# A change to a kernel

A Trainium2 kernel in raw Bass. Each change is traced through the code before it is run; then its result is given, and at the end why.

## The inputs

From the reference program:

~~~python
kernel_name = 'mk_xattn_ffn_d4_seqx_r8_9ecff3'
~~~

The reference program's inputs, by name, type and shape:

~~~text
x: float32 [16, 64, 128]
ctx_1024: float32 [16, 64, 128]
fside_1x16xSxS2_0: float32 [1, 16, 64, 64]
mask_BxS2_if0: int32 [16, 64]
mask_Bx1xSxS2_ik1: int32 [16, 1, 64, 64]
L0_xattn_Wq: float32 [128, 128]
L0_xattn_bq: float32 [128]
L0_xattn_Wk: float32 [128, 128]
L0_xattn_bk: float32 [128]
L0_xattn_Wv: float32 [128, 128]
L0_xattn_bv: float32 [128]
L0_xattn_Wo: float32 [128, 128]
L0_xattn_bo: float32 [128]
L0_ffn_gate_w: float32 [128, 8]
L0_ffn_gate_b: float32 [8]
L0_ffn_rw1: float32 [8, 128, 256]
L0_ffn_rb1: float32 [8, 256]
L0_ffn_rw2: float32 [8, 128, 256]
L0_ffn_rb2: float32 [8, 256]
L0_ffn_rw3: float32 [8, 256, 128]
L0_ffn_rb3: float32 [8, 128]
L0_ffn_sw1: float32 [2, 128, 256]
L0_ffn_sb1: float32 [2, 256]
L0_ffn_sw2: float32 [2, 128, 256]
L0_ffn_sb2: float32 [2, 256]
L0_ffn_sw3: float32 [2, 256, 128]
L0_ffn_sb3: float32 [2, 128]
L1_xattn_wqg: float32 [128]
L1_xattn_bqg: float32 [128]
L1_xattn_wkg: float32 [128]
L1_xattn_bkg: float32 [128]
L1_xattn_wvg: float32 [128]
L1_xattn_bvg: float32 [128]
L1_xattn_wql: float32 [128]
L1_xattn_bql: float32 [128]
L1_xattn_wkl: float32 [128]
L1_xattn_bkl: float32 [128]
L1_xattn_wvl: float32 [128]
L1_xattn_bvl: float32 [128]
L1_xattn_wp: float32 [128]
L1_xattn_bp: float32 [128]
L1_ffn_weight_q: int8 [128, 128]
L1_ffn_weight_scale: float32 [128]
L1_ffn_bias: float32 [128]
L2_xattn_Wk: float32 [128, 128]
L2_xattn_bk: float32 [128]
L2_xattn_Wv: float32 [128, 128]
L2_xattn_bv: float32 [128]
L2_xattn_Wq: float32 [128, 128]
L2_xattn_bq: float32 [128]
L2_xattn_Woff: float32 [80, 128]
L2_xattn_boff: float32 [80]
L2_xattn_Wo: float32 [128, 128]
L2_xattn_bo: float32 [128]
L2_ffn_scores: float32 [512, 8]
L2_ffn_expert_weights: float32 [512, 2]
L2_ffn_expert_indices: int32 [512, 2]
L2_ffn_w1: float32 [8, 128, 512]
L2_ffn_w2: float32 [8, 512, 128]
L2_ffn_bias: float32 [128]
L3_xattn_W_q: float32 [128, 128]
L3_xattn_b_q: float32 [128]
L3_xattn_W_k: float32 [128, 128]
L3_xattn_b_k: float32 [128]
L3_xattn_W_v: float32 [128, 128]
L3_xattn_b_v: float32 [128]
L3_xattn_W_o: float32 [128, 128]
L3_xattn_b_o: float32 [128]
L3_ffn_w_gate: float32 [384, 128]
L3_ffn_w_up: float32 [384, 128]
L3_ffn_w_down: float32 [128, 384]
~~~

## The kernel

This version passes the check below. Parts that the changes do not touch are left out, as marked.

~~~python
from contextlib import ExitStack
import numpy as np
import concourse.bass as bass
from concourse import mybir
P = 128
B, S, D = 16, 64, 128
T = B * S
NT = T // P
H, HD = 16, 8
NK = 5
NE, NSH, TOPK, FH = 8, 2, 2, 256
T2 = 512
# ... lines 13 to 27 left out
NC_EXP = len(COLS)
# ... lines 29 to 31 left out
NQ = NE + NSH
ACT_BLOCKS = (1, 4, 7)
C_ID = 0
# ... lines 35 to 60 left out
        for h2 in range(2):
# ... lines 62 to 75 left out
def over(ap, axis, n):
    wide = ap.unsqueeze(axis)
    shape = list(wide.shape)
    shape[axis] = n
    return wide.broadcast_to(shape)
def build(nc, A, out):
    ctx = ExitStack()
    with ctx:
        def sb(name, shape, dt=F32):
            return ctx.enter_context(nc.sbuf_tensor(name, shape, dt))
        def sem(name):
            return ctx.enter_context(nc.semaphore(name))
        V, G, PE, AC = nc.vector, nc.gpsimd, nc.tensor, nc.scalar
# ... lines 89 to 93 left out
        x_tm = sb("x_tm", [P, NT, D])
        h_tm = sb("h_tm", [P, NT, D])
        h_fm = sb("h_fm", [P, T])
        ctx_fm = sb("ctx_fm", [P, T])
# ... lines 98 to 105 left out
        ps = ctx.enter_context(nc.psum_tensor("ps", [P, 8, 512], F32))
        def row(name):
            return rows[:, ROWS.index(name), :]
        def col(name):
            i = COLS.index(name)
            return cols[:, i:i + 1]
        def mat(name):
            return mats[:, MATS.index(name), :]
        ident = const[:, C_ID:C_ID + P]
        dve_chain, pool_chain = sem("dve_chain"), sem("pool_chain")
        chained = {"dve": 0, "pool": 0}
        def dve_link(ins):
            chained["dve"] += 1
            ins.then_inc(dve_chain, 1)
            V.wait_ge(dve_chain, chained["dve"])
# ... lines 121 to 124 left out
        def pool_link(ins):
            chained["pool"] += 1
            ins.then_inc(pool_chain, 1)
            G.wait_ge(pool_chain, chained["pool"])
        x_in, const_in, ctxf_in, rest_in = [sem("x_in0"), sem("x_in1")], sem("const_in"), sem("ctxf_in"), sem("rest_in")
        cols_in, rows0_in = sem("cols_in"), sem("rows0_in")
        REST = 16 * 11
        moe0_in = sem("moe0_in")
        x_done = sem("x_done")
# ... lines 134 to 140 left out
        block = ctx.enter_context(nc.Block())
        first_mats = 4
        mats0_in = sem("mats0_in")
# ... lines 144 to 164 left out
        def _(act):
            act.dma_start(mats[:, 0:first_mats], A["mats"][:, 0:first_mats]).then_inc(mats0_in, 16)
            act.dma_start(ctx_fm[:], A["ctx_fm"]).then_inc(ctxf_in, 16)
        cleared = sem("cleared")
        TABLE_SET, V4_CLEAR, KV_CLEAR, V4_CLEAR_AGAIN = 1, 2, 3, 4
        table = sb("table", [P, 2])
        @block.gpsimd
        def _(pool):
            G.memset(table[:], 1.0).then_inc(cleared, 1)
            G.memset(v4[:], 0.0).then_inc(cleared, 1)
# ... lines 175 to 177 left out
        n_sub, n_fm = [0], [0]
        stat_ready, std_ready, tr_ready = sem("var"), sem("std"), sem("hT")
        shift_ready, h_first, h_rest = sem("shift"), sem("h_first"), sem("h_rest")
        shift = sb("shift", [P, NT])
        ON_DVE = 5
        def tile_stats(j):
            return V.bn_stats(stats[:, j, :], x_tm[:, j, :])
        def layernorm(feature_major=True, between=None):
# ... lines 186 to 245 left out
        class HalfNorm:
# ... lines 247 to 252 left out
            def moments(self, dve):
                for j in self.tiles:
                    ins = V.bn_aggr(mv[:, j, :], stats[:, j, :])
                dve_link(ins)
                V.tensor_scalar(rstd[:, self.cols], mv[:, self.cols, 1], EPS, None, ALU.add).then_inc(half_var, 1)
            def root(self, act):
                AC.activation(table[:, 1:2], table[:, 0:1], ACT.Sqrt)
                act.wait_ge(half_var, self.m + 1)
                AC.activation(rstd[:, self.cols], rstd[:, self.cols], ACT.Sqrt).then_inc(half_std, 1)
            def factors(self, dve):
                dve.wait_ge(half_std, self.m + 1)
                dve_link(V.reciprocal(rstd[:, self.cols], rstd[:, self.cols]))
                V.scalar_tensor_tensor(out=shift[:, self.cols], in0=mv[:, self.cols, 0], scalar=-1.0,
                                       in1=rstd[:, self.cols], op0=ALU.mult, op1=ALU.mult).then_inc(half_shift, 1)
# ... lines 267 to 272 left out
            def apply_on_dve(self, dve, tiles):
                for i in tiles:
                    j = 4 * self.k + i
                    V.tensor_scalar(h_tm[:, j, :], x_tm[:, j, :], mv[:, j, 0:1], rstd[:, j:j + 1],
                                    ALU.subtract, ALU.mult).then_inc(half_h, 1)
            def wait(self, eng):
                eng.wait_ge(half_h, 4 * self.m + 4)
            def turn(self, pe, bank):
                self.wait(pe)
                for i in range(4):
                    ins = PE.transpose(ps[:, bank, P * i:P * i + P], h_tm[:, 4 * self.k + i, :], ident)
                ins.then_inc(half_hT, 1)
            def keep_turned(self, act, bank):
                act.wait_ge(half_hT, self.m + 1)
                AC.activation(h_fm[:, 512 * self.k:512 * self.k + 512], ps[:, bank, :], ACT.Copy).then_inc(half_hfm, 1)
            def wait_turned(self, eng):
                eng.wait_ge(half_hfm, self.m + 1)
        def all_stats(tiles=range(NT)):
            for j in tiles:
                ins = tile_stats(j)
            dve_link(ins)
        def wait_h_tm(eng):
            eng.wait_ge(h_first, n_sub[0])
            eng.wait_ge(h_rest, 2 * n_sub[0])
        def wait_h_fm(eng, half=1):
            eng.wait_ge(hf_ready, 2 * n_fm[0] - 1 + half)
        k_fm = sb("k_fm", [P, T])
        q_fm = sb("q_fm", [P, T])
        o_fm = sb("o_fm", [P, T])
        SCALE = 1.0 / float(np.sqrt(np.float32(HD)))
        kx = kexp[:].rearrange("p (b h k) -> p b h k", b=B, h=4)
        vx = v4[:].rearrange("p (b c m) -> p b c m", b=B, c=8)
        l2buf = sb("l2buf", [P, 8192])
        bqs = sb("bqs", [P, 2])
        wp_twice = sb("wp_twice", [P, 1])
        bias = arena[:, 8192:9216]
        masks = arena[:, 9216:9728].bitcast(I32).rearrange("p (j k) -> p j k", j=NT)
# ... lines 310 to 323 stand in the diff
                nonf = nonf.bitcast(I32)
                for at in range(0, width, step):
                    v = t[:, at:at + step]
# ... lines 327 to 331 left out
            def expand_keys(dve):
                dve.wait_ge(k_sb, 2)
                for k in range(2):
                    src = over(k_fm[:, 512 * k:512 * k + 512].rearrange("p (b k) -> p b k", b=8), 2, 4)
                    hm = over(over(const[:, C_HM:C_HM + 4], 2, S), 1, 8)
                    ins = V.tensor_tensor(kx[:, 8 * k:8 * k + 8], src, hm, ALU.mult)
                ins.then_inc(kx_ready, 1)
# ... lines 339 to 346 stand in the diff
                if half == 1:
                    V.sem_inc(v_sb, 1)
            def guard_keys(dve):
# ... lines 350 to 357 stand in the diff
                    c0 = (par * 2 + h2) * HD
                    for g in range(4):
                        src = vdup[r, g].rearrange("p b (c h d) -> p b c h d", c=4, h=4)[:, :, :, par * 2 + h2, :]
# ... lines 361 to 404 stand in the diff
                      beside_dve=nothing):
            if masked:
                kx_ready, vx_ready, bq_ok, guard = prepared
            else:
                kx_ready, vx_ready, bq_ok, v_sb = prepared
            s = lambda name: sem(f"{layer}_{name}")
# ... lines 411 to 910 left out
        def _(sp):
            for i, name in enumerate(("w_gate", "w_up")):
                sp.dma_start(wn[:, 3 * i:3 * i + 3, :], A[name].rearrange("(c p) i -> p c i", p=P)).then_inc(rest_in, 16)
            sp.dma_start(wn[:, 6:9, :], A["w_down"].rearrange("p (c i) -> p c i", c=3)).then_inc(rest_in, 16)
# ... lines 915 to 925 left out
        def _(pool):
            pool.wait_ge(scales_ok, 1)
            pool_link(G.tensor_tensor(blocks, blocks, over(winv[:], 2, 32), ALU.mult))
            pool_link(G.tensor_scalar(blocks, blocks, MAGIC, -MAGIC, ALU.add, ALU.add))
            G.tensor_tensor(blocks, blocks, over(wsc[:], 2, 32), ALU.mult).then_inc(wq_ok, 1)
        mask_sb = sb("mask_sb", [P, NT, S], I32)
# ... lines 932 to 940 left out
        def _(sp):
            sp.dma_start(wq8[:], A["wq8"]).then_inc(rest_in, 16)
            sp.dma_start(l2buf[:, 0:26 * P], A["picks"]).then_inc(rest_in, 16)
            for b in range(2):
                sp.dma_start(mask_sb[S * b:S * b + S],
                             A["mask"].rearrange("(j b) s -> b j s", b=2)[b].partition_broadcast(S)).then_inc(rest_in, 16)
# ... lines 947 to 1087 left out
            def _(pool):
                for i in range(2):
                    pool.wait_ge(dve_chain, max_marks[i])
                    G.tensor_tensor(at[:, i], at[:, i], over(m32[:, i], 2, 32), ALU.subtract).then_inc(sub_ok, 1)
# ... lines 1092 to 1104 left out
        l3_keys = (sem("L3_k_ps"), sem("L3_k_sb"))
        def int8_linear(n):
# ... lines 1107 to 1175 left out
            def _(act):
                keys_values_l2_blocks(act, (2, 3), 0)
                act.wait_ge(xT_ps, 1)
                AC.activation(xT, ps[:, 4, :].bitcast(BF16), ACT.Copy).then_inc(xT_ok, 1)
# ... lines 1180 to 1184 left out
        def deformable(n):
            s = lambda name: sem(f"def_{name}")
            q_ps, q_sb, qt_ps, qt_ok, qx_ok = s("q_ps"), s("q_sb"), s("qt_ps"), s("qt"), s("qx")
            off_ps, parts_ok, parts1_ok, mv_ps, ix_ok = s("off_ps"), s("parts0"), s("parts1"), s("moved_ps"), s("ix")
            bc_ps, half_ok, ramp_ok, near_ok = s("bc_ps"), s("half"), s("ramp"), s("near")
            smp_ps, smp_ok, turned = s("sampled_ps"), s("sampled"), s("turned")
            cx_ok = s("ctx_sb")
            v_ok, prod_ok, sc_ok, e_ok, p_ok, c_ok, cT_ps, cT_ok, y_ps = (
                s("sv"), s("prod"), s("scores"), s("exp"), s("weights"), s("ctx"), s("ctxT_ps"), s("ctxT"), s("y"))
            off_sb, edge_ps, edge_ok = s("off_sb"), s("edge_ps"), s("edge")
            kvc = kexp[:].rearrange("p (j h m) -> p j h m", j=NT, h=H)
# ... lines 1196 to 1209 stand in the diff
            t1 = [l2buf[:, 6144:6656], spare[:, 512:1024]]
            parts = [v.bitcast(BF16).rearrange("p (i c) -> p i c", i=3) for v in (l2buf[:, 3840:4608], v4[:, 3136:3904])]
            ixm = l2buf[:, 4608:5632].bitcast(BF16).rearrange("p (g c) -> p g c", g=4)
            qx = l2buf[:, 0:2560].rearrange("p (i r c) -> p i r c", i=2, c=16)
# ... lines 1214 to 1220 stand in the diff
                return c in ACT_BLOCKS
            def on_act(m):
                return len(ACT_BLOCKS) * (m // 10) + sum(c <= m % 10 for c in ACT_BLOCKS)
# ... lines 1224 to 1227 left out
            def _(pe):
# ... lines 1229 to 1238 left out
                pe.wait_ge(l3_keys[1], 2)
                for j in range(NT):
                    for b in range(2):
                        c = (j // 2) * 256 + P * b
# ... lines 1243 to 1277 stand in the diff
                AC.activation(warm, const[:, C_BIAS1:C_BIAS1 + 1], ACT.Exp)
                for k in range(2):
                    act.wait_ge(q_ps, k + 1)
                    AC.activation(q_fm[:, 512 * k:512 * k + 512], ps[:, 6 + k, :], ACT.Identity,
                                  bias=col("L2_xattn_bq")).then_inc(q_sb, 1)
                for g in range(2):
                    act.wait_ge(off_ps, g + 1)
                    AC.activation(off[g], ps[:, 2 + g, :], ACT.Identity,
                                  bias=cols[:, NC_EXP + 4 * NQ + g:NC_EXP + 4 * NQ + g + 1]).then_inc(off_sb, 1)
                    if g == 0:
                        for k in range(2):
                            act.wait_ge(l3_keys[0], k + 1)
                            AC.activation(k_fm[:, 512 * k:512 * k + 512], ps[:, k, :], ACT.Identity,
                                          bias=col("L3_xattn_b_k")).then_inc(l3_keys[1], 1)
            def positions(eng, E, link, g, pairs, done):
# ... lines 1293 to 1296 left out
                eng.wait_ge(off_sb, g + 1)
                eng.wait_ge(scales_ok, 2)
# ... lines 1299 to 1314 left out
                link(E.tensor_copy(parts[g][:, 0, c], o))
                link(E.tensor_tensor(t, o, parts[g][:, 0, c], ALU.subtract))
                E.tensor_scalar(o, o, S - 0.5, S + 0.5, ALU.max, ALU.min)
# ... lines 1318 to 1342 stand in the diff
                dve.wait_ge(qt_ps, 1)
                for c in range(4):
                    src = ps[:, c // 2, 256 * (c % 2):256 * (c % 2) + 256].rearrange("p (b h d) -> p h b d", b=2, h=H)
# ... lines 1346 to 1351 stand in the diff
                    hg, half = units[u]
                    m = 10 * u + c
# ... lines 1354 to 1362 left out
                def sample(w):
# ... lines 1364 to 1367 left out
                    if w >= 1:
                        pe.wait_ge(smp_ok, w)
# ... lines 1370 to 1376 left out
                def turn(w):
                    pe.wait_ge(smp_ok, w + 1)
                    if w >= 1:
                        pe.wait_ge(prod_ok, w)
                        pe.wait_ge(v_ok, w)
# ... lines 1382 to 1388 left out
                pe.wait_ge(ix_ok, 1)
# ... lines 1390 to 1392 left out
                for w in range(NW + 2):
                    if w in MOVE_STEPS[1:]:
                        move(pe, MOVE_STEPS.index(w))
                    if w in EDGE_STEPS:
# ... lines 1397 to 1404 stand in the diff
                        turn(w - 2)
                    for c in chunks(w)[3:]:
# ... lines 1407 to 1435 stand in the diff
                    if u >= 2:
                        act.wait_ge(smp_ps, 2 * (u - 1))
                    AC.activation(hat_rows(u, c), ps[:, m % 3, :], ACT.Relu).then_inc(half_ok, 1)
                def other_side(u, c):
                    m = 10 * u + c
                    act.wait_ge(half_ok, on_act(m))
                    AC.activation(hat_rows(u, c), hat_rows(u, c), ACT.Relu, bias=one, scale=-1.0).then_inc(ramp_ok, 1)
                def exponentials(hg):
                    act.wait_ge(sc_ok, hg + 1)
                    AC.activation(sc[:, hg % 2], sc[:, hg % 2], ACT.Exp).then_inc(e_ok, 1)
                def to_sbuf(w):
                    act.wait_ge(smp_ps, w + 1)
                    if w >= 2:
                        act.wait_ge(turned, w - 1)
# ... lines 1450 to 1461 stand in the diff
                for c in ACT_BLOCKS:
                    other_side(0, c)
                for w in range(NW + 2):
# ... lines 1465 to 1479 left out
                    if w % 4 == 2 and w // 4 + 1 < 4:
# ... lines 1481 to 1499 stand in the diff
                    m = 10 * u + c
                    dve.wait_ge(bc_ps, m + 1)
                    if u >= 2:
                        dve.wait_ge(smp_ps, 2 * (u - 1))
                    V.tensor_scalar(hat_rows(u, c), ps[:, m % 3, :], 0.0, 1.0, ALU.max, ALU.min).then_inc(near_ok, 1)
                def hat(u, c):
# ... lines 1506 to 1542 stand in the diff
                for w in range(NW + 2):
                    for c in chunks(w)[:2]:
# ... lines 1545 to 1553 left out
                    if w == 1:
                        wait_h_tm(dve)
                        dve_link(V.tensor_tensor(x_tm[:], x_tm[:], over(row("L2_xattn_bo"), 1, NT), ALU.add))
                    if w % 4 == 1 and w >= 5:
# ... lines 1558 to 1575 stand in the diff
        m2w1 = weights[:, 0:4096].rearrange("p (e f) -> p e f", e=NE)
# ... lines 1577 to 1593 stand in the diff
                    eq = over(idf[:, :, k], 2, NE)
                    ins = V.tensor_tensor(g2[:, :, k, :], eq, over(const[:, C_IOTA:C_IOTA + NE], 1, 4), ALU.is_equal)
                dve_link(ins)
                for k in range(TOPK):
# ... lines 1598 to 1607 stand in the diff
                        dve.wait_ge(y_added, e)
                    for j in range(4):
                        ins = V.scalar_tensor_tensor(out=x_tm[:, j], in0=ps[:, 4 + e % 2, P * j:P * j + P],
# ... lines 1611 to 1615 left out
                for j in range(4):
                    ins = tile_stats(j)
                dve_link(ins)
# ... lines 1619 to 1638 stand in the diff
                                            m2w2[:, e, k, :], start=(k == 0), stop=(k == 3))
                    ins.then_inc(y_ps, 1)
                up(0)
                for e in range(NE):
# ... lines 1643 to 1648 stand in the diff
                    if e >= 2:
                        act.wait_ge(y_ps, e - 1)
# ... lines 1651 to 1655 left out
        def _(sp):
            sp.wait_ge(x_done, 4)
            sp.dma_start(m2w1, A["moe2_w1"]).then_inc(moe2_in, 16)
            sp.dma_start(m2w2, A["moe2_w2"]).then_inc(moe2_in, 16)
            sp.dma_start(idx[:], A["moe2_idx"]).then_inc(moe2_in, 16)
# ... lines 1661 to 1694 stand in the diff
                V.tensor_scalar(tmp, bias, 0.0, 1e4, ALU.max, ALU.min)
# ... lines 1696 to 1700 left out
            if e in (4, 5, 6):
                if e == 6:
                    dve.wait_ge(l3[1], 4)
# ... lines 1704 to 1713 stand in the diff
            s = lambda name: sem(f"ffn3_{name}")
            col_ok, all_ps, scale_ok = s("max_cols"), s("max_all"), s("scale")
            x_ok, mm_ps, gm_ok, g_ok, sig_ok, st_ok, up_ok, gt_ok, o_ok, y_ps = (
                s("x"), s("products"), s("gate_magic"), s("gate"), s("sigmoid"), s("sigmoid_t"), s("up"),
                s("rounded"), s("out"), s("y"))
            banks = (0, 1, 2, 3, 4, 5, 6, 0, 1, 2, 3, 4)
# ... lines 1720 to 1732 left out
            X, GT, UP, GS, OUT = range(5)
# ... lines 1734 to 1736 left out
            def _(pe):
                pe.wait_ge(x_done, n)
                stay_busy(pe, 3, 0)
# ... lines 1740 to 1899 left out
        def _(sp):
            for k in range(2):
                sp.wait_ge(halves_done, k + 1)
                sp.dma_start(out.rearrange("(j p) d -> p j d", p=P)[:, 4 * k:4 * k + 4], x_tm[:, 4 * k:4 * k + 4])\
                    .then_inc(out_done, 16)
            sp.wait_ge(out_done, 32)
# ... lines 1906 to 1957 left out
~~~

## The check

Each version is built for the chip and then run in the instruction-level simulator with its race detector on. The run must end, and the outputs must be finite and agree with the reference within bounds. A version can fail by a data race, a semaphore race, a deadlock, NaN or inf, wrong values, a read of memory that it has not written, or a refusal by the build. The simulator fills memory that was never written with NaN and refuses most reads of bytes that still belong to an earlier tile.

## Change 1, to the kernel above

~~~diff
--- before.py
+++ after.py
@@ -310,14 +310,13 @@
         seen = arena[:, 9728:10240].rearrange("p (j k) -> p j k", j=NT)
         seen_scale = arena[:, 7168:7680].rearrange("p (j k) -> p j k", j=NT)
         seen_bias = l2buf[:].rearrange("p (j h k) -> p j h k", j=NT, h=H)
-        def keys_values(n, layer, wk, wv, bq, bk, bv, masked, work, banks, ready, keys=None):
-            s = lambda name: sem(f"{layer}_{name}")
-            k_ps, k_sb = keys or (s("k_ps"), s("k_sb"))
+        def last_keys_values(work, banks, keys):
+            s = lambda name: sem(f"L3_{name}")
+            k_ps, k_sb = keys
             kx_ready = s("kx")
             v_ps, v_sb, vx_ready, bq_ok = s("v_ps"), s("v_sb"), s("vx"), s("bq")
             vdup = work[:, 0:2048].rearrange("p (i b e) -> p i b e", i=4, b=4)
             scratch = [work[:, 1024 * i:1024 * i + 1024] for i in range(2, 5)]
-            nb = len(banks)
             def guard(t, width, scratch):
                 step = min(width, 1024)
                 tmp, tmp2, nonf = [v[:, 0:step] for v in scratch]
@@ -339,8 +338,8 @@
             def evacuate(dve, g):
                 dve.wait_ge(rest_in, REST)
                 dve.wait_ge(v_ps, g + 1)
-                V.tensor_tensor(vdup[:, g], ps[:, banks[g % nb], :].rearrange("p (b e) -> p b e", b=4),
-                                over(row(bv), 1, 4), ALU.add).then_inc(v_sb, 1)
+                V.tensor_tensor(vdup[:, g], ps[:, banks[g % 2], :].rearrange("p (b e) -> p b e", b=4),
+                                over(row("L3_xattn_b_v"), 1, 4), ALU.add).then_inc(v_sb, 1)
             def guard_values(dve, half):
                 dve.wait_ge(v_sb, 4)
                 guard(vdup[:, 2 * half:2 * half + 2].rearrange("p i b e -> p (i b e)"), 1024, scratch)
@@ -350,8 +349,8 @@
                 dve.wait_ge(k_sb, 2)
                 guard(k_fm[:], T, scratch)
             def spread_values(act, parts=range(4)):
-                act.wait_ge(v_sb, 5 if masked else 4)
-                act.wait_ge(cleared, V4_CLEAR_AGAIN if masked else V4_CLEAR)
+                act.wait_ge(v_sb, 5)
+                act.wait_ge(cleared, V4_CLEAR_AGAIN)
                 for part in parts:
                     h2, par = part // 2, part % 2
                     r = slice(64 * h2, 64 * h2 + 64)
@@ -361,44 +360,21 @@
                         dst = vx[r, 4 * g:4 * g + 4].rearrange("p b (c t) m -> p b c t m", t=2)[:, :, :, par, c0:c0 + HD]
                         ins = AC.activation(dst, src, ACT.Copy)
                     ins.then_inc(vx_ready, 1)
-            @block.tensor
-            def _(pe):
-                ready(pe)
-                if layer == "L0":
-                    pe.wait_ge(ctxf_in, 16)
-                    pe.wait_ge(mats0_in, 16)
-                else:
-                    pe.wait_ge(rest_in, REST)
-                for k in range(0 if keys else 2):
-                    PE.matmul(ps[:, 6 + k, :], mat(wk), ctx_fm[:, 512 * k:512 * k + 512],
-                              start=True, stop=True).then_inc(k_ps, 1)
-                if not keys:
-                    pe.wait_ge(k_sb, 2)
-                for g in range(4):
-                    if g >= nb:
-                        pe.wait_ge(v_sb, g - nb + 1)
-                    for b in range(4):
-                        for h2 in range(2):
-                            ins = PE.matmul(ps[64 * h2:64 * h2 + 64, banks[g % nb], 128 * b:128 * b + 128],
-                                            ctx_fm[:, (4 * g + b) * S:(4 * g + b + 1) * S], mat(wv),
-                                            start=True, stop=True)
-                    ins.then_inc(v_ps, 1)
-            @block.scalar
-            def _(act):
-                ready(act)
-                act.wait_ge(cols_in, 16)
-                for k in range(0 if keys else 2):
-                    act.wait_ge(k_ps, k + 1)
-                    AC.activation(k_fm[:, 512 * k:512 * k + 512], ps[:, 6 + k, :], ACT.Identity,
-                                  bias=col(bk)).then_inc(k_sb, 1)
+            def values(pe, g):
+                if g == 1:
+                    pe.wait_ge(x_done, 5)
+                if g >= 2:
+                    pe.wait_ge(v_sb, g - 1)
+                for b in range(4):
+                    for h2 in range(2):
+                        ins = PE.matmul(ps[64 * h2:64 * h2 + 64, banks[g % 2], 128 * b:128 * b + 128],
+                                        ctx_fm[:, (4 * g + b) * S:(4 * g + b + 1) * S], mat("L3_xattn_W_v"),
+                                        start=True, stop=True)
+                ins.then_inc(v_ps, 1)
             @block.vector
             def _(dve):
-                ready(dve)
-                dve.wait_ge(const_in, 16)
-                dve.wait_ge(cols_in, 16)
-                V.tensor_scalar(bqs[:, int(masked):int(masked) + 1], col(bq), 1.0 if masked else SCALE, None,
-                                ALU.mult).then_inc(bq_ok, 1)
-            return (kx_ready, vx_ready, bq_ok, guard), (evacuate, guard_keys, expand_keys, guard_values, spread_values, v_sb)
+                V.tensor_scalar(bqs[:, 1:2], col("L3_xattn_b_q"), 1.0, None, ALU.mult).then_inc(bq_ok, 1)
+            return (kx_ready, vx_ready, bq_ok, guard), (values, evacuate, guard_keys, expand_keys, guard_values, spread_values)
         def nothing(eng, t):
             pass
         def attention(n, layer, wq, wo, bo, prepared, masked, bm_ready=None, beside_pe=nothing, beside_act=nothing,
@@ -1196,14 +1172,14 @@
             hats = arena[:].rearrange("p (i r c) -> p i r c", i=2, r=20)
             qt = v4[:, 64:1088].rearrange("p (i h b d) -> p i h b d", i=4, h=H, b=2)
             cxn = v4[:, 1088:2112].rearrange("p (i g c) -> p i g c", i=4, g=4)
-            cx = l2buf[:, 2560:3584].rearrange("p (i b c) -> p i b c", i=4, b=2)
+            late_cx = l2buf[:, 2560:3072].rearrange("p (i b c) -> p i b c", i=2, b=2)
             smp = l2buf[:, 2560:3840].rearrange("p (i k c) -> p i k c", i=2, k=NK)
             prod = v4[:, 2112:2752].rearrange("p (i r c) -> p i r c", i=2, c=16)
             sc = v4[:, 2752:2752 + 320].rearrange("p (i r b) -> p i r b", i=2, b=2)
             mx = v4[:, 3072:3104]
             rs = v4[:, 3104:3136]
             warm = v4[:, 0:1]
-            edge = h_tm[:].rearrange("p j d -> p (j d)")[:, 0:640].rearrange("p (g i c) -> p g i c", g=4, i=4)
+            edge = mask_sb[:].rearrange("p j k -> p (j k)")[:, 0:480].bitcast(F32).rearrange("p (g i c) -> p g i c", g=3, i=4)
             spread_rows = const[:, C_SPREAD:C_SPREAD + 16 * NK]
             spare = ctx_tm[:].rearrange("p j d -> p (j d)")
             off = [l2buf[:, 5632:6144], spare[:, 0:512]]
@@ -1214,7 +1190,8 @@
             sv = l2buf[:, 5632:8192].rearrange("p (i r c) -> p i r c", i=2, c=16)
             turned_ps = ps[:, 6:8, :].rearrange("p k c -> p (k c)")[:, 0:NK * P]
             turned_rows = turned_ps.rearrange("p (r c) -> p r c", c=32)
-            units = [(hg, half) for hg in range(4) for half in range(2)]
+            units = [(hg, half) for half in range(2) for hg in range(4)]
+            early_cx = spare[:, 512:1024].rearrange("p (i b c) -> p i b c", i=2, b=2)
             one = const[:, C_IOTA + 1:C_IOTA + 2]
             qscale = 1.0 / float(np.sqrt(HD))
             def is_act(c):
@@ -1243,35 +1220,43 @@
                         ins = PE.matmul(ps[S * (j % 2):S * (j % 2) + S, c // 512, c % 512:c % 512 + P],
                                         h_fm[:, P * j + S * b:P * j + S * b + S], mat("L2_xattn_Wq"), start=True, stop=True)
                 ins.then_inc(qt_ps, 1)
-            MOVES = ((0, slice(0, 256)), (0, slice(256, 512)), (1, slice(0, 512)), (2, slice(0, 512)), (3, slice(0, 512)))
-            MOVE_STEPS = (None, 0, 1, 5, 7)
-            def move(pe, k):
-                hg, c = MOVES[k]
-                if k == 3:
-                    pe.wait_ge(edge_ok, 1)
-                if k >= 1:
-                    pe.wait_ge(ix_ok, k)
-                    pe.wait_ge(parts1_ok, 1 if hg < 2 else 2)
+            MOVE_STEPS = (None, 0, 1, 3, 5, 7, 9, 11)
+            def moved(u):
+                hg, half = units[u]
+                return hg, slice(256 * half, 256 * half + 256)
+            def move(pe, u):
+                hg, c = moved(u)
+                edges = sum(step < MOVE_STEPS[u] for step in EDGE_STEPS) if u else 0
+                if edges:
+                    pe.wait_ge(edge_ok, edges)
+                if u >= 1:
+                    pe.wait_ge(ix_ok, u)
+                if u >= 2:
+                    pe.wait_ge(parts1_ok, (1, 2, 3)[max(u // 2 - 1, 0)])
                 for i in range(3):
                     ins = PE.matmul(ps[:, 3, c], picks_b[:, 20 + 3 * (hg % 2) + i, :], parts[hg // 2][:, i, c],
                                     start=(i == 0), stop=(i == 2))
                 ins.then_inc(mv_ps, 1)
-            EDGE_STEPS = (1, 9)
+            EDGE_STEPS = (2, 4, 8, 12)
             def turn_edge(pe, g):
-                pe.wait_ge(ix_ok, (3, 5)[g])
-                pe.wait_ge(parts1_ok, g + 1)
-                for i in range(4):
-                    ins = PE.matmul(ps[:, 3, 80 * i:80 * i + 80], off[g][:, P * i:P * i + P], spread_rows,
+                pe.wait_ge(ix_ok, 1 + sum(step < EDGE_STEPS[g] for step in MOVE_STEPS[1:]))
+                if g >= 1:
+                    pe.wait_ge(parts1_ok, g)
+                for i in range(2):
+                    j = 2 * (g // 2) + i
+                    ins = PE.matmul(ps[:, 3, 80 * i:80 * i + 80], off[g % 2][:, P * j:P * j + P], spread_rows,
                                     start=True, stop=True)
                 ins.then_inc(edge_ps, 1)
             def keep_edge(act, g):
                 act.wait_ge(edge_ps, g + 1)
-                AC.activation(edge[:, 2 * g:2 * g + 2].rearrange("p g i c -> p i g c"),
-                              ps[:, 3, 0:320].rearrange("p (i g c) -> p i g c", i=4, g=2), ACT.Identity,
+                if g >= 3:
+                    act.wait_ge(p_ok, g - 2)
+                AC.activation(edge[:, g % 3].rearrange("p (h i) c -> p i h c", h=2),
+                              ps[:, 3, 0:160].rearrange("p (i h c) -> p i h c", i=2, h=2), ACT.Identity,
                               bias=const[:, C_LAST:C_LAST + 1], scale=-0.5).then_inc(edge_ok, 1)
-            def keep_positions(act, k):
-                hg, c = MOVES[k]
-                act.wait_ge(mv_ps, k + 1)
+            def keep_positions(act, u):
+                hg, c = moved(u)
+                act.wait_ge(mv_ps, u + 1)
                 AC.activation(ixm[:, hg, c], ps[:, 3, c], ACT.Identity, bias=const[:, C_BIAS1:C_BIAS1 + 1]).then_inc(ix_ok, 1)
             @block.scalar
             def _(act):
@@ -1318,25 +1303,33 @@
                 link(E.tensor_copy(parts[g][:, 1, c], t))
                 E.tensor_tensor(parts[g][:, 2, c], t, parts[g][:, 1, c], ALU.subtract).then_inc(done, 1)
             NW = 2 * len(units)
+            moe2_bias = []
             def chunks(w):
                 return list(range(5 * (w % 2), 5 * (w % 2) + 5)) if w // 2 + 1 < len(units) else []
             def hat_rows(u, c):
                 return hats[:, u % 2, 2 * c:2 * c + 2, :].rearrange("p r c -> p (r c)")
-            def weigh(eng, E, link, hg):
-                eng.wait_ge(p_ok, hg + 1)
-                eng.wait_ge(v_ok, 4 * hg + 4)
-                values = sv[:, hg % 2].rearrange("p r (b d) -> p (r b) d", b=2)
-                link(E.tensor_tensor(values, values, over(sc[:, hg % 2].rearrange("p r b -> p (r b)"), 2, HD), ALU.mult))
-                by_k = sv[:, hg % 2].rearrange("p (i k h) c -> p i k (h c)", i=4, k=NK)
+            def weigh(eng, E, link, g):
+                eng.wait_ge(p_ok, g + 1)
+                eng.wait_ge(v_ok, 4 * g + 4)
+                values = sv[:, g % 2].rearrange("p r (b d) -> p (r b) d", b=2)
+                link(E.tensor_tensor(values, values, over(sc[:, g % 2].rearrange("p r b -> p (r b)"), 2, HD), ALU.mult))
+                by_k = sv[:, g % 2].rearrange("p (i k h) c -> p i k (h c)", i=4, k=NK)
                 link(E.tensor_tensor(by_k[:, :, 0:2], by_k[:, :, 0:2], by_k[:, :, 2:4], ALU.add))
                 link(E.tensor_tensor(by_k[:, :, 0], by_k[:, :, 0], by_k[:, :, 1], ALU.add))
-                E.tensor_tensor(cxn[:, :, hg], by_k[:, :, 0], by_k[:, :, 4], ALU.add).then_inc(c_ok, 1)
+                E.tensor_tensor(cxn[:, 2 * (g // 2):2 * (g // 2) + 2, 2 * (g % 2):2 * (g % 2) + 2].rearrange("p i h c -> p h i c"),
+                                by_k[:, :, 0].rearrange("p (h i) c -> p h i c", h=2),
+                                by_k[:, :, 4].rearrange("p (h i) c -> p h i c", h=2), ALU.add).then_inc(c_ok, 1)
             @block.gpsimd
             def _(pool):
+                positions(pool, G, pool_link, 1, slice(0, 4), parts1_ok)
                 positions(pool, G, pool_link, 0, slice(4, 8), parts1_ok)
-                positions(pool, G, pool_link, 1, slice(0, 8), parts1_ok)
-                for hg in range(3):
-                    weigh(pool, G, pool_link, hg)
+                positions(pool, G, pool_link, 1, slice(4, 8), parts1_ok)
+                weigh(pool, G, pool_link, 0)
+                pool.wait_ge(p_ok, 1)
+                pool_link(G.tensor_tensor(x_tm[:, 4:NT], x_tm[:, 4:NT], over(row("L2_ffn_bias"), 1, 4), ALU.add))
+                moe2_bias.append(chained["pool"])
+                for g in range(1, 3):
+                    weigh(pool, G, pool_link, g)
             @block.vector
             def _(dve):
                 positions(dve, V, dve_link, 0, slice(0, 4), parts_ok)
@@ -1346,6 +1339,37 @@
                     bias = over(row("L2_xattn_bq").rearrange("p (h d) -> p h d", h=H), 2, 2)
                     ins = V.tensor_tensor(qt[:, c], src, bias, ALU.add)
                 ins.then_inc(qt_ok, 1)
+            def turn_context(pe, half, cx, bank):
+                pe.wait_ge(cx_ok, half + 1)
+                for i in range(2):
+                    for b in range(2):
+                        ins = PE.transpose(ps[:, bank, 256 * i + P * b:256 * i + P * b + P], cx[:, i, b, :], ident)
+                ins.then_inc(cT_ps, 1)
+            def project_context(pe, half, bank):
+                pe.wait_ge(cT_ok, half + 1)
+                for i in range(4):
+                    j = 4 * half + i
+                    ins = PE.matmul(ps[:, bank, P * i:P * i + P], o_fm[:, P * j:P * j + P], mat("L2_xattn_Wo"),
+                                    start=True, stop=True)
+                ins.then_inc(y_ps, 1)
+            def keep_context(act, half, cx):
+                act.wait_ge(c_ok, 2 * half + 2)
+                for b in range(2):
+                    src = cxn[:, 2 * half:2 * half + 2].rearrange("p i g (h b d) -> p i (g h) b d", h=4, b=2)[:, :, :, b, :]
+                    ins = AC.activation(cx[:, :, b, :].rearrange("p i (h d) -> p i h d", h=H), src, ACT.Copy)
+                ins.then_inc(cx_ok, 1)
+            def keep_turned_context(act, half, bank):
+                act.wait_ge(cT_ps, half + 1)
+                dst = o_fm[:, 512 * half:512 * half + 512].rearrange("p (i t b q) -> p i t b q", i=2, t=2, b=2)
+                src = ps[:, bank, :].rearrange("p (i b t q) -> p i t b q", i=2, b=2, t=2)
+                for i in range(2):
+                    ins = AC.activation(dst[:, i], src[:, i], ACT.Copy)
+                ins.then_inc(cT_ok, 1)
+            def add_context(dve, half, bank):
+                t = slice(4 * half, 4 * half + 4)
+                dve.wait_ge(y_ps, half + 1)
+                dve_link(V.tensor_tensor(x_tm[:, t], x_tm[:, t], ps[:, bank, :].rearrange("p (j d) -> p j d", j=4), ALU.add))
+                all_stats(range(4 * half, 4 * half + 4))
             @block.tensor
             def _(pe):
                 def broadcast(u, c):
@@ -1397,8 +1421,8 @@
                         turn_edge(pe, EDGE_STEPS.index(w))
                     if w == 0:
                         sample(0)
-                    if w in (0, 2, 6, 10):
-                        pe.wait_ge(ix_ok, {0: 2, 2: 3, 6: 4, 10: 5}[w])
+                    if w % 2 == 0 and chunks(w):
+                        pe.wait_ge(ix_ok, w // 2 + 2)
                     for c in chunks(w)[:3]:
                         broadcast(w // 2 + 1, c)
                     if w >= 2:
@@ -1407,29 +1431,24 @@
                         broadcast(w // 2 + 1, c)
                     if 0 < w < NW:
                         sample(w)
-                pe.wait_ge(cx_ok, 1)
-                for jp in range(4):
-                    for b in range(2):
-                        ins = PE.transpose(ps[:, jp // 2, 256 * (jp % 2) + P * b:256 * (jp % 2) + P * b + P],
-                                           cx[:, jp, b, :], ident)
-                    if jp % 2 == 1:
-                        ins.then_inc(cT_ps, 1)
-                for k in range(2):
-                    pe.wait_ge(cT_ok, k + 1)
-                    for i in range(4):
-                        j = 4 * k + i
-                        ins = PE.matmul(ps[:, 2 + k, P * i:P * i + P], o_fm[:, P * j:P * j + P], mat("L2_xattn_Wo"),
-                                        start=True, stop=True)
-                    ins.then_inc(y_ps, 1)
+                    if w == 14:
+                        pe.wait_ge(edge_ok, 4)
+                        turn_context(pe, 0, early_cx, 3)
+                    if w == 15:
+                        project_context(pe, 0, 3)
+                late_norm.turn(pe, 3)
             @block.scalar
             def _(act):
-                def spread_q(hg):
+                def spread_q(g):
                     act.wait_ge(qt_ok, 1)
-                    if hg >= 2:
-                        act.wait_ge(prod_ok, 4 * (hg - 1))
-                    src = over(qt[:, :, 4 * hg:4 * hg + 4].rearrange("p i h b d -> p i (h b d)"), 2, NK)
-                    dst = qx[:, hg % 2].rearrange("p (i k h) c -> p i k (h c)", i=4, k=NK)
-                    AC.activation(dst, src, ACT.Copy, scale=qscale).then_inc(qx_ok, 1)
+                    if g >= 2:
+                        act.wait_ge(prod_ok, 4 * (g - 1))
+                    dst = qx[:, g % 2].rearrange("p (g i k h) c -> p g i k (h c)", g=2, i=2, k=NK)
+                    for h2 in range(2):
+                        hg = 2 * (g % 2) + h2
+                        src = over(qt[:, 2 * (g // 2):2 * (g // 2) + 2, 4 * hg:4 * hg + 4].rearrange("p i h b d -> p i (h b d)"), 2, NK)
+                        ins = AC.activation(dst[:, h2], src, ACT.Copy, scale=qscale)
+                    ins.then_inc(qx_ok, 1)
                 def ramp(u, c):
                     m = 10 * u + c
                     act.wait_ge(bc_ps, m + 1)
@@ -1450,12 +1469,12 @@
                     AC.activation(smp[:, w % 2].rearrange("p k (b q) -> p b k q", b=2),
                                   ps[:, 4:6, 0:NK * S].rearrange("p b (k q) -> p b k q", k=NK), ACT.Copy).then_inc(smp_ok, 1)
                 def keep_values(w):
-                    hg, jp = w // 4, w % 4
+                    g, r = w // 4, w % 4
                     act.wait_ge(turned, w + 1)
                     act.wait_ge(prod_ok, w + 1)
-                    if jp == 0 and hg >= 2:
-                        act.wait_ge(c_ok, hg - 1)
-                    AC.activation(sv[:, hg % 2, 20 * jp:20 * jp + 20], turned_rows[:, :, 16:32], ACT.Copy).then_inc(v_ok, 1)
+                    if r == 0 and g >= 2:
+                        act.wait_ge(c_ok, g - 1)
+                    AC.activation(sv[:, g % 2, 20 * r:20 * r + 20], turned_rows[:, :, 16:32], ACT.Copy).then_inc(v_ok, 1)
                 keep_positions(act, 0)
                 for c in ACT_BLOCKS:
                     ramp(0, c)
@@ -1481,19 +1500,15 @@
                         spread_q(w // 4 + 1)
                     if w % 4 == 2 and w >= 6:
                         exponentials(w // 4 - 1)
+                    if w == 13:
+                        keep_context(act, 0, early_cx)
+                    if w == 15:
+                        keep_turned_context(act, 0, 3)
+                    if w == 16:
+                        late_norm.root(act)
                 exponentials(3)
-                act.wait_ge(c_ok, 4)
-                for b in range(2):
-                    src = cxn[:].rearrange("p i g (h b d) -> p i (g h) b d", h=4, b=2)[:, :, :, b, :]
-                    ins = AC.activation(cx[:, :, b, :].rearrange("p i (h d) -> p i h d", h=H), src, ACT.Copy)
-                ins.then_inc(cx_ok, 1)
-                for k in range(2):
-                    act.wait_ge(cT_ps, k + 1)
-                    dst = o_fm[:, 512 * k:512 * k + 512].rearrange("p (i t b q) -> p i t b q", i=2, t=2, b=2)
-                    src = ps[:, k, :].rearrange("p (i b t q) -> p i t b q", i=2, b=2, t=2)
-                    for i in range(2):
-                        ins = AC.activation(dst[:, i], src[:, i], ACT.Copy)
-                    ins.then_inc(cT_ok, 1)
+                late_norm.apply_on_act(act, (2, 3))
+                late_norm.keep_turned(act, 3)
             @block.vector
             def _(dve):
                 def near(u, c):
@@ -1506,37 +1521,37 @@
                     if not is_act(c):
                         near(u, c)
                 def multiply(w):
-                    hg, jp = w // 4, w % 4
+                    g, r = w // 4, w % 4
                     dve.wait_ge(turned, w + 1)
-                    if jp == 0:
-                        dve.wait_ge(qx_ok, hg + 1)
-                    V.tensor_tensor(prod[:, w % 2], turned_rows[:, :, 0:16], qx[:, hg % 2, 20 * jp:20 * jp + 20],
+                    if r == 0:
+                        dve.wait_ge(qx_ok, g + 1)
+                    V.tensor_tensor(prod[:, w % 2], turned_rows[:, :, 0:16], qx[:, g % 2, 20 * r:20 * r + 20],
                                     ALU.mult).then_inc(prod_ok, 1)
                 def add_up(w):
-                    hg, jp, pr = w // 4, w % 4, prod[:, w % 2]
+                    g, r, pr = w // 4, w % 4, prod[:, w % 2]
                     dve.wait_ge(prod_ok, w + 1)
-                    if jp == 0 and hg >= 2:
-                        dve.wait_ge(c_ok, hg - 1)
-                    dve_link(V.tensor_reduce(sc[:, hg % 2, 20 * jp:20 * jp + 20, :],
+                    if r == 0 and g >= 2:
+                        dve.wait_ge(c_ok, g - 1)
+                    dve_link(V.tensor_reduce(sc[:, g % 2, 20 * r:20 * r + 20, :],
                                              pr.rearrange("p r (b d) -> p r b d", b=2), AX.X, ALU.add))
-                def by_point(hg):
-                    v = sc[:, hg % 2].rearrange("p (i k h) b -> p i (h b) k", i=4, k=NK)
+                def by_point(g):
+                    v = sc[:, g % 2].rearrange("p (i k h) b -> p i (h b) k", i=4, k=NK)
                     return v, lambda t: t.rearrange("p (i c) -> p i c", i=4)
-                def keep_inside(hg):
-                    v = sc[:, hg % 2].rearrange("p r b -> p (r b)")
-                    dve_link(V.tensor_tensor(v, v, edge[:, hg].rearrange("p i c -> p (i c)"), ALU.mult))
-                def softmax(hg):
-                    v, ic = by_point(hg)
-                    dve.wait_ge(edge_ok, hg // 2 + 1)
-                    keep_inside(hg)
+                def keep_inside(g):
+                    v = sc[:, g % 2].rearrange("p r b -> p (r b)")
+                    dve_link(V.tensor_tensor(v, v, edge[:, g % 3].rearrange("p i c -> p (i c)"), ALU.mult))
+                def softmax(g):
+                    v, ic = by_point(g)
+                    dve.wait_ge(edge_ok, g + 1)
+                    keep_inside(g)
                     dve_link(V.tensor_reduce(ic(mx), v, AX.X, ALU.max))
                     V.tensor_tensor(v, v, over(ic(mx), 3, NK), ALU.subtract).then_inc(sc_ok, 1)
-                def normalise(hg):
-                    v, ic = by_point(hg)
-                    dve.wait_ge(e_ok, hg + 1)
+                def normalise(g):
+                    v, ic = by_point(g)
+                    dve.wait_ge(e_ok, g + 1)
                     dve_link(V.tensor_reduce(ic(rs), v, AX.X, ALU.add))
                     V.reciprocal(rs, rs)
-                    keep_inside(hg)
+                    keep_inside(g)
                     V.tensor_tensor(v, v, over(ic(rs), 3, NK), ALU.mult).then_inc(p_ok, 1)
                 for c in range(10):
                     hat(0, c)
@@ -1558,18 +1573,35 @@
                         softmax(w // 4 - 1)
                     if w % 4 == 3 and w >= 7:
                         normalise(w // 4 - 1)
+                    if w == 16:
+                        add_context(dve, 0, 3)
+                        late_norm.moments(dve)
+                    if w == 17:
+                        late_norm.factors(dve)
+                        late_norm.apply_on_dve(dve, (0, 1))
                 normalise(3)
                 weigh(dve, V, dve_link, 3)
-                for k in range(2):
-                    dve.wait_ge(y_ps, k + 1)
-                    dve_link(V.tensor_tensor(x_tm[:, 4 * k:4 * k + 4], x_tm[:, 4 * k:4 * k + 4],
-                                             ps[:, 2 + k, :].rearrange("p (j d) -> p j d", j=4), ALU.add))
-                    all_stats(range(4 * k, 4 * k + 4))
+            def late_half_pe(pe, step):
+                if step == 0:
+                    pe.wait_ge(v_ok, NW)
+                    turn_context(pe, 1, late_cx, 6)
+                else:
+                    project_context(pe, 1, 7)
+            def late_half_act(act, step):
+                if step == 0:
+                    keep_context(act, 1, late_cx)
+                else:
+                    keep_turned_context(act, 1, 6)
+            def late_half_dve(dve):
+                dve.wait_ge(pool_chain, moe2_bias[0])
+                add_context(dve, 1, 7)
                 V.sem_inc(x_done, 1)
+            return late_half_pe, late_half_act, late_half_dve, smp_ps, smp_ok, cx_ok
         @block.tensor
         def _(pe):
             pe.wait_ge(picks_ok, 1)
-        deformable(4)
+        late_norm = HalfNorm(0)
+        late_half_pe, late_half_act, late_half_dve, def_smp_ps, def_smp_ok, def_cx_ok = deformable(4)
         moe2_in = sem("moe2_in")
         BIAS_IN = 64 + 48
         bm_ready = sem("bias_seen")
@@ -1577,17 +1609,15 @@
         m2w2 = weights[:, 4096:8192].rearrange("p (e k d) -> p e k d", e=NE, k=4)
         idx = sb("idx", [P, 4, TOPK], I32)
         gw = sb("gw", [P, 4, TOPK])
-        def moe2(n, beside_experts, beside_gelu):
+        def moe2(n, beside_products, beside_experts, beside_gelu):
             s = lambda name: sem(f"moe2_{name}")
             up_ps, g_ok, y_ps, y_added, gates_ok = s("up_ps"), s("gelu"), s("y"), s("y_added"), s("gates")
             hid = arena[:, 0:4096].rearrange("p (i k t) -> p i k t", i=2, k=4)
             idf = arena[:, 4096:4104].rearrange("p (j k) -> p j k", j=4)
             g2 = arena[:, 4128:4192].rearrange("p (j k e) -> p j k e", j=4, k=2)
             gates = arena[:, 4192:4224].rearrange("p (j e) -> p j e", j=4)
-            layernorm()
             @block.vector
             def _(dve):
-                beside_experts(dve, -1)
                 dve.wait_ge(moe2_in, 64)
                 dve_link(V.tensor_copy(idf, idx[:]))
                 for k in range(TOPK):
@@ -1598,10 +1628,8 @@
                     ins = V.tensor_tensor(g2[:, :, k, :], g2[:, :, k, :], over(gw[:, :, k], 2, NE), ALU.mult)
                 dve_link(ins)
                 dve_link(V.tensor_tensor(gates, g2[:, :, 0, :], g2[:, :, 1, :], ALU.add))
-                wait_h_tm(dve)
-                dve_link(V.tensor_tensor(x_tm[:], x_tm[:], over(row("L2_ffn_bias"), 1, NT), ALU.add))
-                for j in range(4, NT):
-                    tile_stats(j)
+                late_norm.wait(dve)
+                dve_link(V.tensor_tensor(x_tm[:, 0:4], x_tm[:, 0:4], over(row("L2_ffn_bias"), 1, 4), ALU.add))
                 for e in range(NE):
                     dve.wait_ge(y_ps, e + 1)
                     if e >= 1:
@@ -1619,20 +1647,20 @@
                 V.sem_inc(x_done, 1)
             @block.tensor
             def _(pe):
-                wait_h_fm(pe)
+                late_norm.wait_turned(pe)
                 pe.wait_ge(moe2_in, 64)
                 def up(e):
                     for k in range(4):
                         if e >= 1:
                             pe.wait_ge(g_ok, 4 * (e - 1) + k + 1)
-                        elif k >= 2:
-                            pe.wait_ge(l3_v_sb, 4 if k == 2 else 3)
                         PE.matmul(ps[:, k, :], m2w1[:, e, P * k:P * k + P], h_fm[:, 0:T2], start=True, stop=True)\
                             .then_inc(up_ps, 1)
                 def down(e):
                     pe.wait_ge(g_ok, 4 * e + 4)
                     if e >= 2:
                         pe.wait_ge(y_added, e - 1)
+                    else:
+                        pe.wait_ge(def_smp_ok, 16)
                     for j in range(4):
                         for k in range(4):
                             ins = PE.matmul(ps[:, 4 + e % 2, P * j:P * j + P], hid[:, e % 2, k, P * j:P * j + P],
@@ -1643,6 +1671,7 @@
                     if e + 1 < NE:
                         up(e + 1)
                     down(e)
+                    beside_products(pe, e)
             @block.scalar
             def _(act):
                 for e in range(NE):
@@ -1661,34 +1690,34 @@
             sp.dma_start(gw[:], A["moe2_gw"]).then_inc(moe2_in, 16)
         @block.gpsimd
         def _(pool):
-            pool.wait_ge(h_first, n_sub[0] + 1)
-            pool.wait_ge(h_rest, 2 * (n_sub[0] + 1))
+            pool.wait_ge(def_cx_ok, 2)
             G.memset(v4[:], 0.0).then_inc(cleared, 1)
         @block.sync
         def _(sp):
-            sp.wait_ge(x_done, 5)
+            sp.wait_ge(def_smp_ps, 16)
             sp.wait_ge(moe2_in, 64)
             sp.dma_start(masks, A["attn_mask"].rearrange("(j p) k -> p j k", p=P)).then_inc(moe2_in, 16)
             for b in range(2):
                 sp.dma_start(bias[S * b:S * b + S].rearrange("p (h k) -> p h k", h=H),
                              A["attn_bias"].rearrange("h q k -> q h k")).then_inc(moe2_in, 16)
-        def free_after_5(eng):
-            eng.wait_ge(x_done, 5)
-        l3, (evacuate, guard_keys, expand_keys, guard_values, spread_values, l3_v_sb) = keys_values(
-            6, "L3", "L3_xattn_W_k", "L3_xattn_W_v", "L3_xattn_b_q", "L3_xattn_b_k", "L3_xattn_b_v",
-            True, l2buf[:, 0:5120], (6, 7, 3, 2), free_after_5, keys=l3_keys)
+        l3, (values, evacuate, guard_keys, expand_keys, guard_values, spread_values) = last_keys_values(
+            l2buf[:, 0:5120], (6, 7), l3_keys)
         seen_order = (7, 6, 5, 4, 3, 2, 1, 0)
         most = arena[:, 7680:8192].rearrange("p (j k) -> p j k", j=NT)
         def beside_experts(dve, e):
-            if e < 0:
-                for g in range(4):
-                    evacuate(dve, g)
-            elif e == 0:
+            if e == 0:
+                late_half_dve(dve)
                 guard_keys(dve)
             elif e == 1:
+                evacuate(dve, 0)
+                evacuate(dve, 1)
                 expand_keys(dve)
-            elif e in (2, 3):
-                guard_values(dve, e - 2)
+            elif e == 2:
+                evacuate(dve, 2)
+                evacuate(dve, 3)
+                guard_values(dve, 0)
+            elif e == 3:
+                guard_values(dve, 1)
             if e == 3:
                 tmp = arena[:, 6144:7168]
                 dve.wait_ge(moe2_in, BIAS_IN)
@@ -1704,10 +1733,21 @@
                 for j in seen_order[3 * (e - 4):3 * (e - 3)]:
                     V.tensor_tensor(seen_bias[:, j], bias.rearrange("p (h k) -> p h k", h=H),
                                     over(most[:, j], 1, H), ALU.min).then_inc(bm_ready, 1)
+        def beside_products(pe, e):
+            if e < 2:
+                late_half_pe(pe, e)
+            elif e == 2:
+                values(pe, 0)
+                values(pe, 1)
+            elif e == 3:
+                values(pe, 2)
+                values(pe, 3)
         def beside_gelu(act, e):
+            if e < 2:
+                late_half_act(act, e)
             if e >= 5:
                 spread_values(act, {5: (0, 1), 6: (2,), 7: (3,)}[e])
-        moe2(5, beside_experts, beside_gelu)
+        moe2(5, beside_products, beside_experts, beside_gelu)
         layernorm()
         attention(6, "L3", "L3_xattn_W_q", "L3_xattn_W_o", "L3_xattn_b_o", l3, True, bm_ready)
         def ffn3(n):
~~~

### Trace

1. Hunks in order.
 - `keys_values` becomes `last_keys_values`. Its PE, ACT and DVE blocks go, and `values(pe, g)` takes banks 6 and 7.
 - `cx` becomes `late_cx` (l2buf 2560:3072) and `early_cx` (spare 512:1024). `edge` moves from h_tm to mask_sb with 3 slots.
 - `units` now has half outermost. MOVE_STEPS, EDGE_STEPS, `move`, `turn_edge`, `keep_edge` and `keep_positions` change (bank 3, `ix_ok`, `edge_ok`, `parts1_ok`).
 - Pool runs three `positions` calls, then weigh 0, a bias add on x_tm 4:8, and weigh 1 and 2.
 - Context helpers are added (bank 3 early, banks 6 and 7 late). Softmax groups are indexed by g.
 - moe2 drops `layernorm()` for `late_norm`, gains `beside_products`, and `down` waits on `def_smp_ok`. The v4 memset and the mask loads wait on `def_cx_ok` and `def_smp_ps`.

2. Group arithmetic. NW = 16, and w covers unit w//2. Group g = w//4 holds units 2g and 2g+1: g=0 is hg 0,1 of half 0, g=1 is hg 2,3 of half 0, and g=2 is hg 0,1 of half 1. `spread_q` uses hg = 2*(g%2)+h2 and qt rows 2*(g//2) onward, and `weigh` writes the same block of cxn. The row order (h i) agrees with r = w%4. The body of `sample` is left out, so its own indices cannot be checked.

3. Do bank 3 moves deadlock or overlap? Moves fall at w = 0,1,3,5,7,9,11 and edges at w = 2,4,8,12.
 - `turn_edge` waits for ix_ok 3, 4, 6 and 8, which are the moves already kept.
 - move(3) at w=3 waits for edge_ok 1, move(4) for 2, move(6) for 3.
 - The broadcast at w=4 waits for ix_ok 4, supplied by the move at w=3; the one at w=12 waits for 8, supplied by the move at w=11.
 The counts meet, and bank 3 alternates cleanly between the two uses.

4. parts1_ok in `move`: the index `max(u // 2 - 1, 0)` gives 1 for u=2,3, 2 for u=4,5, and 3 for u=6,7. Pool's calls are (1, first half), (0, second half), (1, second half). So move(4), at w=5, is the first PE wait for the completion of `positions(0, slice(4, 8))`. For the parts operands themselves this is exact.

5. Edge slots: 3*160 = 480 fits mask_sb's 512 words. `edge[:, g % 3]` for g=3 reuses slot 0 after p_ok >= 1, which normalise(0) sets after its last `keep_inside`. The slot reuse closes there. Earlier readers of mask_sb are on lines left out.

6. Which bytes does `turn_edge` read, and do they still live? `off = [l2buf[:, 5632:6144], spare[:, 0:512]]`.
 - g=0 at w=2 reads off[0] columns 0:256, l2buf 5632:5888.
 - g=1 at w=4 reads off[1] columns 0:256.
 - g=2 at w=8 has j = 2,3 and reads off[0] columns 256:512, l2buf 5888:6144.
 The neighbour is `sv = l2buf[:, 5632:8192]`, with slot i=0 at 5632:6912, where 80 rows of 16 are 1280 words. `keep_values(w)` writes rows 20*r to 20*r+20, i.e. 320 words: w=0 writes 5632:5952, w=1 writes 5952:6272, w=2 writes 6272:6592, w=3 writes 6592:6912. So by w=4 or 5, off[0]'s second half holds sampled values, while turn_edge(2) still wants clamped positions from it. The old version read all of off[0] in turn_edge(0) at w=1.

7. Is the writer of those bytes even ordered before `keep_values`? Pool's second call works on g=0, pairs 4 to 8, columns 256:512: `E.tensor_scalar(o, o, S - 0.5, S + 0.5, ALU.max, ALU.min)` in place, with temporaries in t1[0] = l2buf 6144:6656. Its completion is parts1_ok 2. Consider what keep_values(0) depends on: `act.wait_ge(turned, w + 1)` and `prod_ok`. turned 1 needs PE's turn(0) at w=2. Up to then PE has passed move(1), move(2) and turn_edge(0). Those ask for ix_ok 1, for ix_ok 2 with parts1_ok 1, and for ix_ok 3; g=0 adds no parts1 wait. DVE's multiply(0) needs only turned and qx_ok. No printed line demands parts1_ok 2 before move(4) at w=5. The first ACT writes, 5888:5952 from w=0 and 5952:6272 from w=1, therefore have no edge from Pool's reads and writes of 5888:6144.

8. Did the old order close this? There the first Pool call was `positions(pool, G, pool_link, 0, slice(4, 8), parts1_ok)` and move(1) at w=0 waited `parts1_ok` >= 1, before any turn. The new call order moved it behind a whole extra Pool call and loosened that wait. Pool's elementwise work is slow by the Trainium skill's GPSIMD engine reference (roughly 2x VectorE on two-input ops), so overlap is plausible in time as well. ACT lines 1465 to 1479 are left out; a hidden parts1 wait there cannot be assumed.

9. SBUF engines run independently, as the Trainium skill's architecture overview says: without a semaphore, shared memory is a hazard. Pool and ACT therefore conflict on l2buf 5888:6144. Even if Pool finished early, turn_edge(2) would multiply overwritten words and give finite wrong edge factors for groups 2 and 3.

10. Remaining places.
 - early_cx shares t1[1]. keep_context(0) waits for c_ok 2 at w=13, and ACT has passed move(6)'s dependence on parts1_ok 3, so it closes.
 - late_cx overlaps smp, which closes on turned 16 seen by keep_values(15).
 - Pool's bias add on x_tm 4:8 follows p_ok 1, after DVE's w=1 add, and `moe2_bias[0]` orders DVE's later add.
 - The second PSUM use waits for v_ok 16 before bank 6. prod_ok 16 was met by ACT before v_ok 16, so the read of `turned_ps` is done.

11. Forecast: the unordered ACT write of sv slot 0 against Pool's positions for off[0] second half is met first, at about w=2 or 3. The wrong edge factors at w=8 come later and would remain as wrong values if the race were not reported. A data race is expected.

Verdict before the run: it fails with a data race (chance of passing: 7 in 100).

### Result

The version failed with a data race.

~~~text
RaceCondition: Single-core race (core 0)
WRITE(l2buf) without proper synchronization with prior op WRITE(l2buf) which is Pool instruction #57, but this WRITE is only synchronized with Pool instructions through #44.
Prior Instruction I-2460 :  PL TensorScalarPtr wait:S[pool_chain]>=32 out=[dt.float32@l2buf_set+5888:[[8192, 128], [1, 256]]] in=[dt.float32@l2buf_set+5888:[[8192, 128], [1, 256]], 63.5, 64.5] op0=AluOpType.max reverse0=False op1=AluOpType.min reverse1=False apply_transpose=False is_tensor_scalar_addr=False is_scalar_tensor_tensor=False is_tensor_tensor_scan=False negate_second_output=False 
Current Instruction I-3230 : ACT Activation wait:S[def_prod]>=1 out=[dt.float32@l2buf_set+5632:[[8192, 128], [1, 320]]] in=[dt.float32@ps_set+3088:[[4096, 128], [32, 20], [1, 16]], 0, 1, 0] func=ActivationFunctionType.Copy  update:S[def_sv]++1
~~~

## Trying a fix

Steps 6 and 7 found it: I-3230 is `keep_values(0)` writing 5632:5952; I-2460, Pool #57, clamps 5888:6144; ACT is ordered only through #44. Waiting cannot preserve `off[0]` until `turn_edge(2)`; it needs other bytes, likely idle in `h_tm`, and `t1[0]`, which is exposed to the same missing order, can move with it.

~~~diff
--- before.py
+++ after.py
@@ -1183,6 +1183,7 @@
             spread_rows = const[:, C_SPREAD:C_SPREAD + 16 * NK]
             spare = ctx_tm[:].rearrange("p j d -> p (j d)")
-            off = [l2buf[:, 5632:6144], spare[:, 0:512]]
-            t1 = [l2buf[:, 6144:6656], spare[:, 512:1024]]
+            h_spare = h_tm[:].rearrange("p j d -> p (j d)")
+            off = [h_spare[:, 512:1024], spare[:, 0:512]]
+            t1 = [h_spare[:, 0:512], spare[:, 512:1024]]
             parts = [v.bitcast(BF16).rearrange("p (i c) -> p i c", i=3) for v in (l2buf[:, 3840:4608], v4[:, 3136:3904])]
             ixm = l2buf[:, 4608:5632].bitcast(BF16).rearrange("p (g c) -> p g c", g=4)
~~~

`sv` no longer overlaps either operand. ACT writes `off[0]` after `q_ps` reaches 2, likely after both halves of `h_tm` were transposed; `late_norm` writes only words 0:512, after the positions are finished. The space total is unchanged. The risks are a hidden reader of `h_tm`, a left-out line relying on the old place, or a second fault in the new `mask_sb`, context or half-norm ordering. Chance of passing: 73 in 100.

The patched version passed the check.

The pass confirms that `off[0]` and `t1[0]` are safe in `h_tm`, clear of `sv`; that place rests partly on left-out lines. The patch cures both the race and the lost positions, adds no wait and keeps the change's order. What it gives up is `h_tm` as free scratch until the positions are used. The two moves were not tested apart, and the patched version was not run on a chip.

## Why change 1 failed

Two engines may touch the same bytes, where at least one of them writes, only if something orders the two accesses; the message applies that rule. The Trainium skill's architecture overview calls unsynced access to the same memory a real hazard, so a chip is exposed too (not run).

In the passing kernel Pool's g=0 call ran first, `move(1)` at w=0 waited for `parts1_ok` 1, and `turn_edge(0)` read all of `off[0]` before `turn(0)`.

The trace in hindsight. The forecast was right. Steps 6 and 7 decided it, and they hold.

Step 9 is false in "finite wrong edge factors for groups 2 and 3". `turn_edge(2)` fills only `edge` slot 2, for group 2. Group 3 comes from `off[g % 2]` = `off[1]`, in `spare[:, 0:512]`, which `sv` does not touch. Step 1 is also wrong that the DVE block of `keys_values` goes: the diff keeps an `@block.vector` in `last_keys_values` that writes `bqs[:, 1:2]`, without the old waits. The forecast does not rest on this.

Step 8's timing remark is an estimate and is not needed. Step 8 left ACT's unseen lines open, and the result settles that they hold no sufficient wait. Steps 2 and 5 left the body of `sample` and earlier readers of `mask_sb` open; the patched version's pass found no fault there. The overwritten positions are absent from that version.

To carry over. When a change reorders producer calls that share one counting semaphore, or moves a scratch buffer's last read later, recheck each overlapping view: find which wait now covers each producer, and which write next reuses the bytes before that last read.
